# A change to a kernel

A Trainium2 kernel in raw Bass. Each change is traced through the code before it is run; then its result is given, and at the end why.

## The inputs

From the reference program:

~~~python
kernel_name = 'mk_gnn_preln_d4_gnn_r16_0a44e4'
~~~

The reference program's inputs, by name, type and shape:

~~~text
x: float32 [6250, 128]
src: int32 [200000]
dst: int32 [200000]
edge_type_8: int32 [200000]
edge_weight1: float32 [200000, 1]
L0_gnn_W: float32 [128, 256]
L0_gnn_b: float32 [128]
L1_gnn_W1: float32 [128, 128]
L1_gnn_b1: float32 [128]
L1_gnn_W2: float32 [128, 1]
L1_gnn_b2: float32 [1]
L1_gnn_W4: float32 [128, 128]
L1_gnn_b4: float32 [128]
L2_gnn_Wp: float32 [128, 128]
L2_gnn_bp: float32 [128]
L2_gnn_Wl: float32 [128, 128]
L2_gnn_bl: float32 [128]
L2_gnn_Wr: float32 [128, 128]
L3_gnn_weight: float32 [8, 128, 128]
L3_gnn_loop_weight: float32 [128, 128]
~~~

## The kernel

This version passes the check below. Parts that the changes do not touch are left out, as marked.

~~~python
import concourse.bass as bass
from concourse import mybir
from concourse.alu_op_type import AluOpType as ALU
from contextlib import ExitStack
import itertools
ACT = mybir.ActivationFunctionType
AXX = mybir.AxisListType.X
F32, I32, U32, BF16 = mybir.dt.float32, mybir.dt.int32, mybir.dt.uint32, mybir.dt.bfloat16
P = 128
TPG = 4
WIN = 64
CH = 4
# ... lines 13 to 18 left out
PACK = 2
PACK_SHARE = 1168 / 1563
LATE_TURN, LATE_ADD = 5, 3
BUNDLE = 128
SPARE_COLS = 8
OFF_LOAD = 8
PACKS3 = ((4, 36), (2, 76), (1, 148))
WIN3, SLOTS3, NQ3 = 2, 16, 3
HEAD_END, HEAD_WIN, HEAD_SPAN, HEAD_BATCH = 66, 16, 11, 4
# ... lines 28 to 30 left out
MULTIPLY_STEP = 7
H_FIRST, H_VECTOR = 4, 4
KEYS3_TURNS = {3: "keys3_rows", 6: "keys3_spread", 9: "keys3_keys", 13: "keys3_total", 15: "keys3_outside"}
EARLY = 2
# ... lines 35 to 41 stand in the diff
    def __init__(self, handle):
        self.handle, self.value = handle, 0
    def up(self, by=1):
        self.value += by
        return self.value
def gnn_program(nc, ins, out):
# ... lines 48 to 55 left out
    ng = -(-nt // TPG)
    nr = -(-nt // P)
    npt = int(PACK_SHARE * nt + 1e-6) // TPG * TPG
    npg = npt // TPG
    npk = npt // PACK
    needed = [-(-(39 * (k + 1) * PACK * P + 4 * n_edges) // (2 * n_edges)) for k in range(npk)]
    bundles = []
    while not bundles or bundles[-1][-1] < npk - 1:
        k0 = bundles[-1][-1] + 1 if bundles else 0
# ... lines 65 to 71 stand in the diff
    wmax = max(width_of)
    w_sections = [(k, k + sum(1 for _ in itertools.takewhile(lambda w: w == width_of[k], width_of[k:])), width_of[k])
                  for k in range(npk) if k == 0 or width_of[k - 1] != width_of[k]]
    off_cols = 144
    off_rows = -(-npk // off_cols)
# ... lines 77 to 101 left out
    g_sections = [(v, v + sum(1 for k in itertools.takewhile(lambda k: k == g_keys[v], g_keys[v:])), *g_keys[v])
                  for v in range(len(g_keys)) if v == 0 or g_keys[v - 1] != g_keys[v]]
    chunk_at = [next((u for u, members in enumerate(bundles) if n_nodes * (members[0] * PACK) ** 2 >= ((c + m) * P + MARGIN) * nt * nt), None)
                if (c + m) * P <= floors[g_bundle_of[npg]] else None for c, m in chunks]
    ceiling = min(npad, -(-(n_nodes * npt * npt // (nt * nt) + MARGIN) // (CH * P)) * CH * P)
    u_floors = [max([0] + [(c + m) * P for (c, m), r in zip(chunks, chunk_at) if r is not None and r <= u])
                for u in range(len(bundles))]
# ... lines 109 to 114 stand in the diff
    packs3 = [(t, n) for k, (n, end) in enumerate(PACKS3) for t in range(PACKS3[k - 1][1] if k else 0, end, n)]
    pack3_of = {t0 + j: k for k, (t0, n) in enumerate(packs3) for j in range(n)}
    per3 = SLOTS3 // WIN3
# ... lines 118 to 122 left out
    with ExitStack() as ctx:
# ... lines 124 to 139 left out
        counts = h[:, :, :].rearrange("p b f -> p (b f)").bitcast(BF16).rearrange("p (s q w) -> p s q w", s=2, w=BUNDLE)
# ... lines 141 to 159 left out
        col_node = sb("col_node", [P, len(bundles)])
# ... lines 161 to 164 left out
        for words in (3 * TPG * P, 2 * TPG * P, 2 * P):
# ... lines 166 to 209 left out
        key = sb("key", [P, npt])
        key3 = key[:, 0:nth]
        rest0 = key[:, 0:2 * CH * P].rearrange("p (s b f) -> p s b f", s=2, f=P)
        wsum = sb("wsum", [BUNDLE, P + 2])
        gsum = sb("gsum", [P, P + 2])
        sum3 = wsum[:, 0:P]
# ... lines 216 to 222 stand in the diff
        pairs_at = [v.bitcast(BF16) for v in pair_words]
        onehb = oneh_words[:, 0:NONE * TPG * P // 2].bitcast(BF16).rearrange("p (s t w) -> p s t w", s=NONE, w=P)
        onesb = sb("onesb", [P, P], BF16)
# ... lines 226 to 237 left out
        ones = sb("ones", [P, P])
        iota_b = sb("iota_b", [P, P])
        iota_p = sb("iota_p", [P, 1])
        iota_p2 = sb("iota_p2", [P, 1])
# ... lines 242 to 265 left out
        s_prep = sem("s_prep")
        s_prepT = sem("s_prepT")
# ... lines 268 to 297 left out
        s_cev = sem("s_cev")
# ... lines 299 to 324 left out
        s_rows = sem("s_rows")
# ... lines 326 to 329 left out
        s_lo = sem("s_lo")
# ... lines 331 to 335 left out
        gen_sems = [{k: ctx.enter_context(nc.semaphore(f"g{layer}_{k}")) for k in
# ... lines 337 to 368 left out
        def bcast(v, m):
# ... lines 370 to 372 left out
        plan = []
# ... lines 374 to 382 left out
        win, n_bias = {}, {}
# ... lines 384 to 429 left out
        def plan_split(layer, c, m, ready, slot=None):
# ... lines 431 to 446 left out
        def plan_splits(todo):
            parts = [plan_split(2, c, m, split_ready[c], k % 3) for k, (c, m) in enumerate(todo)]
# ... lines 449 to 616 left out
        def plan_edges_in():
# ... lines 618 to 620 left out
            for v in range(len(edge_maps)):
                for b0 in range(0, nr, CH):
                    k, free = take_bank()
                    turned_at, copied = s_prepT.up(), s_prep.up()
                    plan.append(("edges_turn", dict(v=v, b0=b0, m=min(CH, nr - b0), bank=k, free=free, flt=n_flt,
                                                    turned=turned_at, copied=copied)))
# ... lines 627 to 633 stand in the diff
            plan.append(("weights", dict()))
            n_turned.extend((s_prepT.up(), s_prep.up()) for _ in turned)
            for _ in range(EDGES_ROUND - WEIGHTS_ROUND):
                yield
            for k, _ in enumerate(plan_edges_in()):
                if k == -(-nr // CH):
                    win["turned"], win["dst"] = s_prep.value, s_prep.up(len(sections) + len(g_sections))
# ... lines 641 to 643 left out
            win["start"], win["rows"] = s_prep.value, s_rows.up(n_rows)
            yield
            win["base"] = s_prep.value
            plan.append(("sources", win))
            win["src"] = s_prep.up(4 + len(w_sections))
# ... lines 649 to 657 stand in the diff
        win["all"] = s_prep.up()
        plan.append(("windows", win))
        for k in win["banks"]:
            give_bank(k, s_prep, win["prep"])
# ... lines 662 to 664 left out
        def plan_heads(rel):
# ... lines 666 to 668 left out
            def scatter(g, one, row):
# ... lines 670 to 673 left out
                plan.append(("scatter_h", dict(g=g, slot=g % NSLOT, bank=e % 3, first=first, last=last, one=one, row=row,
                                               copy=n_copy.get(e - 3, 0), put=n_put.get(e - 3, 0))))
                if last:
                    k, at = e // HEAD_BATCH, e % HEAD_BATCH
# ... lines 678 to 683 left out
            def finish(k):
                members = head_batches[k]
# ... lines 686 to 713 left out
        def plan_edges(layer):
# ... lines 715 to 790 left out
            def plan_packs(t_lo, t_hi, nqs):
# ... lines 792 to 796 left out
                def count(i):
# ... lines 798 to 802 left out
                    for b, q0 in enumerate(range(0, nb, per_bank)):
                        q1 = min(nb, q0 + per_bank)
# ... lines 805 to 808 left out
                        st["parts"].append((bank, q0, q1, n_cev.get(bank, 0) if start else 0, signals, s_count.value))
                    n_cnt[i] = s_count.value
                    plan.append(("count", st))
                    if stop:
                        j = k - bundles[u][0]
# ... lines 814 to 820 stand in the diff
                            plan.append(("store", dict(u=u, cev=s_cev.value)))
                            h_store[u % 2] = s_cst[u % 2].up(16)
                running = iter(())
# ... lines 824 to 856 left out
            def plan_dense3():
# ... lines 858 to 876 left out
                for i in range(nt3 + NQ3 - 1):
# ... lines 878 to 883 left out
                    if t >= 0:
# ... lines 885 to 890 left out
                        if t == t0 + n - 1:
                            n_cev3[k] = s_cev3.up()
                            plan.append(("evict3", dict(place=(k % per3) * w3, bank=2 * (k % 2), half=half, done=n_cnt3[t],
                                                        mult=n_mult.get(u - 1, 0) if k % per3 == 0 else 0)))
# ... lines 895 to 932 left out
            plan.append(("edges_begin", dict(layer=layer, tabh=s_tabh.value, tab=[s.value for s in s_tab], node=s_node.value,
                                             relu=s_relu.value, hT=s_hT.value, mm=s_mm.value, h=s_h.value, sub=s_sub.value,
                                             lo=s_lo.value)))
# ... lines 936 to 970 left out
            for turn in range(turns):
# ... lines 972 to 976 left out
                for waiting, n_ready in ((by_group, first_bundle + len(n_gadd)), (by_pack, len(n_added))):
                    if free and waiting and len(running) < (0, 1, 2, 2)[layer] and n_ready >= waiting[0][0]:
                        _, i, c, m = waiting.pop(0)
# ... lines 980 to 1073 left out
        def general_vector(e, layer, sums, lo, hi, in_packs):
            q = gen_sems[layer]
            idx = tables[layer][1]
            with e.Fori(lo, hi) as g:
                cols = bass.ds(g * TPG, TPG)
# ... lines 1079 to 1101 left out
                if layer == 1:
# ... lines 1103 to 1108 left out
                    e.tensor_reduce(out=zed[:, 0, :], in_=gen_pd, axis=AXX, op=ALU.add).then_inc(q["z"], 1)
# ... lines 1110 to 1146 left out
        def general_tensor(e, layer, sums):
            q = gen_sems[layer]
            at = P if layer == 1 else 0
# ... lines 1150 to 1159 left out
        def sync_program(sp):
# ... lines 1161 to 1180 left out
            for kind, st in plan:
# ... lines 1182 to 1185 left out
                elif kind == "park":
# ... lines 1187 to 1189 left out
                    sp.wait_ge(s_rows.handle, win["rows"])
# ... lines 1191 to 1196 left out
                elif kind == "store":
                    u = st["u"]
                    sp.wait_ge(s_cev.handle, st["cev"])
                    sp.dma_start(cnt_d[u, :, :], counts[:, u % 2, :, :].rearrange("p q w -> p (q w)")).then_inc(s_cst[u % 2].handle, 16)
# ... lines 1201 to 1228 left out
                elif kind == "split_lo":
                    c, m = st["c"], st["m"]
                    sp.wait_ge(s_lo.handle, st["lo"])
# ... lines 1232 to 1245 left out
                elif kind == "edges_begin" and st["layer"] == 2:
# ... lines 1247 to 1249 left out
                    sp.wait_ge(s_lo.handle, st["lo"])
# ... lines 1251 to 1256 left out
                elif kind == "fetch_window":
                    g, v = st["g"], st["v"]
                    sl, m = g % 3, tiles[g]
                    if st["first"]:
# ... lines 1261 to 1264 left out
                        sp.dma_start(pwin[:, v % 2, :], tab_pb[bass.ds(start, P), :]).then_inc(s_pw[v % 2].handle, 16)
# ... lines 1266 to 1279 left out
        def gpsimd_program(pool):
            pool.memset(ident[:, :], 0.0).then_inc(s_const.handle, 1)
            pool.memset(ones[:, :], 1.0).then_inc(s_const.handle, 1)
            pool.memset(onesb[:, :], 1.0).then_inc(s_const.handle, 1)
# ... lines 1284 to 1294 left out
            for kind, st in plan:
# ... lines 1296 to 1306 left out
                elif kind == "edges_begin":
# ... lines 1308 to 1311 left out
                    if st["layer"] == 2:
                        pool.wait_ge(s_lo.handle, st["lo"])
# ... lines 1314 to 1355 left out
        def scalar_program(act):
# ... lines 1357 to 1362 left out
            for kind, st in plan:
                if kind == "weights":
                    act.wait_ge(s_wgt.handle, n_wgt)
                elif kind == "edges_begin" and st["layer"] == 0:
                    act.wait_ge(s_mm.handle, st["mm"])
                    act.wait_ge(s_tabh.handle, st["tabh"])
                    act.wait_ge(s_sub.handle, st["sub"])
                    for k in range(2):
# ... lines 1371 to 1377 stand in the diff
                        act.wait_ge(s_prep.handle, win[seen])
                        act.activation(scratch[:, a:b], iota_b[:, 0:1].to_broadcast([P, b - a]), ACT.Relu, scale=0.0
                                       ).then_inc(s_zero.handle, 1)
                elif kind == "inside":
                    kept = 3 * rblk + 4 * npt
# ... lines 1383 to 1407 left out
                elif kind == "turn":
# ... lines 1409 to 1412 left out
                    act.copy(hT_at_slot[slot][:, 0:m * P], turn_banks[slot][:, 0:m * P]).then_inc(s_hT.handle, 1)
                elif kind == "p_out":
# ... lines 1415 to 1419 left out
                    act.copy(stage[:, slot, 0:m, :], v).then_inc(s_relu.handle, 1)
# ... lines 1421 to 1425 left out
                elif kind == "rel":
# ... lines 1427 to 1430 left out
                    act.copy(stage_rel[:, sl, 0:half], node_banks[st["bank"][0]][:, 0:half]).then_inc(s_relu.handle, 1)
# ... lines 1432 to 1460 left out
                elif kind in ("split_hi", "split_mid", "split_lo"):
                    c, m = st["c"], st["m"]
                    rest = (rest0 if st["layer"] == 0 else rest2)[:, st["slot"], 0:m, :]
                    if kind == "split_hi":
                        act.wait_ge((s_h if st["layer"] == 0 else s_relu).handle, st["ready"])
                        act.copy(h3[:, c:c + m, 0:P], h[:, c:c + m, :]).then_inc(s_part.handle, 1)
                    elif kind == "split_mid":
                        act.wait_ge(s_sub.handle, st["sub"])
                        act.copy(h3[:, c:c + m, P:2 * P], rest).then_inc(s_part.handle, 1)
                    else:
# ... lines 1471 to 1477 stand in the diff
                    off = act.snap(off_regs[k % OFF_LOAD], min_val=0, max_val=BUNDLE - w)
                    if k == 0:
                        act.wait_ge(s_clean.handle, 2)
# ... lines 1481 to 1483 left out
                        act.wait_ge(s_cst[slot].handle, st["store"])
                    if st["before"]:
                        act.wait_ge(s_cev.handle, st["before"])
# ... lines 1487 to 1494 stand in the diff
                    if st["turn"]:
                        act.wait_ge(s_turn.handle, st["turn"])
                    act.copy(wsum[0:width, 0:P + 1], ps[st["bank"]][0:width, 2 * P:3 * P + 1]).then_inc(s_wlo.handle, 1)
                elif kind == "evict3":
                    act.wait_ge(s_count3.handle, st["done"])
                    if st["mult"]:
                        act.wait_ge(s_mult3.handle, st["mult"])
# ... lines 1502 to 1505 left out
                elif kind == "sum3":
                    act.wait_ge(s_mult3.handle, st["mult"])
                    if st["rels_free"]:
                        act.wait_ge(s_rels3.handle, st["rels_free"])
                    act.copy(sum3[:, 0:st["width"]], ps[4][:, 0:st["width"]]).then_inc(s_sum3.handle, 1)
                elif kind == "out3":
# ... lines 1512 to 1514 left out
                    act.copy(out3[0:st["slots"], :], ps[4][0:st["slots"], P:2 * P]).then_inc(s_out3.handle, 1)
                elif kind == "far_out":
# ... lines 1517 to 1520 left out
                    at = 0 if st["layer"] == 1 else 2 * P
                    act.copy(gsum[:, 0:n_part], far_banks[st["v"] % 2][:, at:at + n_part]).then_inc(s_glo.handle, 1)
                elif kind == "heads_begin":
                    act.wait_ge(s_node.handle, st["node"])
                elif kind == "sum_h":
                    at = st["at"] * P
# ... lines 1527 to 1529 left out
                    act.copy(sums_head[:, st["half"], at:at + P], far3_banks[st["bank"]][:, 0:P]).then_inc(s_hsum.handle, 1)
# ... lines 1531 to 1549 left out
        def vector_program(dve):
# ... lines 1551 to 1555 left out
            for kind, st in plan:
                if kind == "weights":
                    for (_, dstv), (turned_at, _) in zip(turned, n_turned):
                        dve.wait_ge(s_prepT.handle, turned_at)
                        dve.tensor_copy(dstv[:, :], ps_t[1][:, 0:P]).then_inc(s_prep.handle, 1)
                    dve.wait_ge(s_wgt.handle, n_wgt)
                elif kind == "edges_f32":
# ... lines 1563 to 1568 left out
                    dve.scalar_tensor_tensor(out=f_rel, in0=f_src, scalar=float(n_rel), in1=f_rel,
                                             op0=ALU.mult, op1=ALU.add).then_inc(s_prep.handle, 1)
                elif kind == "edges_turn":
                    b0, m = st["b0"], st["m"]
                    dve.wait_ge(s_prepT.handle, st["turned"])
# ... lines 1574 to 1596 left out
                elif kind == "ln_scale":
# ... lines 1598 to 1601 left out
                    dve.scalar_tensor_tensor(out=nmr[:, c:c + m], in0=mv[:, c:c + m, 0], scalar=-1.0,
                                             in1=rstd[:, c:c + m], op0=ALU.mult, op1=ALU.mult).then_inc(s_ln.handle, 1)
# ... lines 1604 to 1642 left out
                    dve.tensor_copy(stage_rel[:, sl, half:2 * half], node_banks[st["bank"][1]][:, 0:half]
                                    ).then_inc(s_node.handle, 1)
# ... lines 1645 to 1648 left out
                    dve.tensor_copy(to[:, c:c + m], node_banks[st["bank"]][:, 0:m]).then_inc(s_node.handle, 1)
# ... lines 1650 to 1687 left out
                elif kind in ("split_hi", "split_mid"):
                    c, m = st["c"], st["m"]
                    rest = (rest0 if st["layer"] == 0 else rest2)[:, st["slot"], 0:m, :]
                    if kind == "split_hi":
                        if st["free"]:
                            dve.wait_ge(s_lo.handle, st["free"])
# ... lines 1694 to 1734 left out
                elif kind == "add_h":
                    e, at = st["e"], P + st["j"] * HEAD_WIN
# ... lines 1737 to 1740 left out
                    dve.tensor_tensor(out=a, in0=a, in1=far3_banks[st["bank"]][:, at:at + HEAD_WIN], op=ALU.add
                                      ).then_inc(s_add.handle, 1)
# ... lines 1743 to 1775 left out
                elif kind == "far_out" and st["layer"] != 1:
                    bank = far_banks[st["v"] % 2]
                    dve.wait_ge(s_glo.handle, st["lo"])
# ... lines 1779 to 1814 left out
                    dve.tensor_tensor(out=wsum[0:width, 0:P], in0=ps[st["bank"]][0:width, P:2 * P], in1=wsum[0:width, 0:P], op=ALU.add
                                      ).then_inc(s_wev.handle, 1)
                    dve.wait_ge(s_wev.handle, st["wmid"])
                    dve.tensor_tensor(out=wsum[0:width, 0:P], in0=ps[st["bank"]][0:width, 0:P], in1=wsum[0:width, 0:P], op=ALU.add
                                      ).then_inc(s_wev.handle, 1)
# ... lines 1820 to 1836 left out
                elif kind == "hidden":
# ... lines 1838 to 1842 left out
                    dve.tensor_tensor(out=v, in0=v, in1=rows_hp[st["slot"]][:, 0:m, 0:P], op=ALU.subtract
                                      ).then_inc(s_diff.handle, 1)
# ... lines 1845 to 1847 left out
                    dve.scalar_tensor_tensor(out=hid[:, sl, 0:m * P].rearrange("p (t f) -> p t f", f=P), in0=v, scalar=0.0,
                                             in1=bcast(w2, m), op0=ALU.max, op1=ALU.mult).then_inc(s_hid.handle, 1)
# ... lines 1850 to 1863 left out
                        last.then_inc(s_onecol.handle, 1)
                    dve.drain().then_inc(s_gen.handle, 1)
        n_words = 5 * npt + ng * TPG
# ... lines 1867 to 1873 stand in the diff
        def window_rows():
            return (scratch[0:1, row_at[1]:row_at[2]], scratch[0:1, row_at[6]:row_at[7]].bitcast(BF16),
                    scratch[0:1, row_at[3]:row_at[4]].bitcast(I32))
        def vector_rows(dve, st):
            gd = dst_rel[:, 0:ng * TPG].rearrange("p (g t) -> p g t", t=TPG)
            first = dst_rel[:, 0:npt].rearrange("p (k t) -> p k t", t=PACK)[0:1, :, 0]
            bundle_row = scratch[0:1, row_at[2]:row_at[3]]
            dve.wait_ge(s_prep.handle, st["turned"])
            for u0, u1, n_p, floor in sections:
                a, b = bundles[u0][0], bundles[u0][0] + (u1 - u0) * n_p
                dve.tensor_scalar(bundle_row[:, u0:u1], first[:, a:b].rearrange("p (u n) -> p u n", n=n_p)[:, :, 0],
                                  float(ceiling - P), float(floor), ALU.min, ALU.max).then_inc(s_prep.handle, 1)
            for v0, v1, n_g, floor in g_sections:
                a, b = g_bundles[v0][0], g_bundles[v0][0] + (v1 - v0) * n_g
                dve.tensor_scalar(bundle_row[:, len(bundles) + v0:len(bundles) + v1],
                                  gd[0:1, a:b, 0].rearrange("p (v n) -> p v n", n=n_g)[:, :, 0], float(npad - P), float(floor),
                                  ALU.min, ALU.max).then_inc(s_prep.handle, 1)
# ... lines 1891 to 1912 stand in the diff
                                bundle_row[:, len(bundles) + v0:len(bundles) + v1].unsqueeze(2).to_broadcast([1, v1 - v0, n_g])
                                ).then_inc(s_rows.handle, 1)
            for u0, u1, n_p, floor in sections:
                pool.tensor_tensor(out=by_bundle(offset, u0, u1, n_p), in0=by_bundle(first, u0, u1, n_p),
                                  in1=bundle_row[:, u0:u1].unsqueeze(2).to_broadcast([1, u1 - u0, n_p]), op=ALU.subtract
                                  ).then_inc(s_rows.handle, 1)
            pool.memset(wrong[:, 0:1], 0.0).then_inc(s_rows.handle, 1)
            pool.memset(pack_row[:, 0:1], 0.0).then_inc(s_rows.handle, 1)
# ... lines 1921 to 1945 stand in the diff
                              ).then_inc(s_rows.handle, 1)
            pool.tensor_scalar(offset, offset, BUNDLE - 1.0, None, ALU.min).then_inc(s_rows.handle, 1)
            n += 3
            pool.wait_ge(s_rows.handle, n)
            pool.tensor_tensor(out=offset, in0=offset, in1=reach, op=ALU.subtract).then_inc(s_rows.handle, 1)
            n += 1
            for a, b in folds:
                pool.tensor_tensor(out=wrong[:, 0:b - a], in0=wrong[:, 0:b - a], in1=wrong[:, a:b], op=ALU.add).then_inc(s_rows.handle, 1)
                n += 1
# ... lines 1955 to 1961 stand in the diff
            n += 2
            assert n == n_rows
        def vector_sources(dve, st):
            u_blk, u_row = (words[:, k * npt:(k + 1) * npt].bitcast(U32) for k in range(2))
            f_blk, wvec = (words[:, k * npt:(k + 1) * npt] for k in (2, 3))
# ... lines 1967 to 1969 left out
            dve.tensor_scalar(u_blk, idx_src[:, 0:npt], 7, None, ALU.logical_shift_right).then_inc(s_prep.handle, 1)
            dve.tensor_scalar(u_row, idx_src[:, 0:npt], P - 1, None, ALU.bitwise_and).then_inc(s_prep.handle, 1)
            for a, b, w in w_sections:
                dve.memset(wvec[:, a * PACK:b * PACK], float(w)).then_inc(s_prep.handle, 1)
# ... lines 1974 to 1977 left out
        def vector_windows(dve, st):
            half = 512 * PACK
            gd = dst_rel[:, 0:ng * TPG].rearrange("p (g t) -> p g t", t=TPG)
            pd = dst_rel[:, 0:npt].rearrange("p (k t) -> p k t", t=PACK)
            u_blk = words[:, 0:npt].bitcast(U32)
# ... lines 1983 to 1992 stand in the diff
            dve.tensor_tensor(out=key[:, half:npt].rearrange("p (k t) -> p k t", t=PACK), in0=pd[:, 512:npk, :],
                              in1=high_bank[:, 0:npk - 512].unsqueeze(2).to_broadcast([P, npk - 512, PACK]), op=ALU.subtract
                              ).then_inc(s_prep.handle, 1)
            dve.tensor_tensor(out=until_k[:, 0:511, :], in0=pd[:, 0:511, :],
                              in1=low_bank[:, 1:512].unsqueeze(2).to_broadcast([P, 511, PACK]), op=ALU.is_le
# ... lines 1998 to 2001 left out
            dve.memset(until_k[:, npk - 1:npk, :], 1.0).then_inc(s_prep.handle, 1)
            n += 7
            dve.wait_ge(s_prep.handle, n)
            dve.tensor_tensor(out=gd, in0=gd, in1=group_bank[:, 0:ng].unsqueeze(2).to_broadcast([P, ng, TPG]),
                              op=ALU.subtract).then_inc(s_prep.handle, 1)
            dve.tensor_scalar(win_node[:, :], group_bank[:, 0:ng], iota_p[:, 0:1], None, ALU.add).then_inc(s_prep.handle, 1)
            dve.scalar_tensor_tensor(out=f_in, in0=key[:, :], scalar=0.0, in1=until, op0=ALU.is_ge, op1=ALU.mult
# ... lines 2009 to 2031 stand in the diff
            gd = dst_rel[:, 0:ng * TPG].rearrange("p (g t) -> p g t", t=TPG)
            gi = words[:, 5 * npt:n_words].rearrange("p (g t) -> p g t", t=TPG)
            n = st["prep"]
            dve.scalar_tensor_tensor(out=gi, in0=gd, scalar=float(P), in1=gi, op0=ALU.is_lt, op1=ALU.mult
# ... lines 2036 to 2039 left out
            dve.wait_ge(s_prepT.handle, st["total"])
# ... lines 2041 to 2043 left out
        def rows3():
            at = 9 * nt3
            return tmp_words[0:1, at:at + nt3], tmp_words[0:1, at + nt3:at + nt3 + len(bundles3) * SLOTS3]
        def heads_row():
            at = 10 * nt3 + len(bundles3) * SLOTS3 + nth - nt3
# ... lines 2049 to 2051 left out
        def vector_keys3_rows(dve):
            first_row, first_col = rows3()
            n_packs = len(packs3)
            at = 8 * nt3
# ... lines 2056 to 2104 left out
        def vector_keys3_keys(dve, st):
            idx, u_rel, u_blk, u_row = (tmp_words[:, k * nt3:(k + 1) * nt3].bitcast(U32) for k in range(4))
            f_rel, f_blk, f_key, f_in = (tmp_words[:, k * nt3:(k + 1) * nt3] for k in range(4, 8))
# ... lines 2108 to 2132 left out
            dve.tensor_scalar(key3[:, 0:nt3], f_rel, 1.0, None, ALU.subtract).then_inc(s_key3.handle, 1)
# ... lines 2134 to 2151 left out
            dve.tensor_scalar(key3[:, nt3:nth], head_key, 1.0, None, ALU.subtract).then_inc(s_key3.handle, 1)
            dve.drain().then_inc(s_key3.handle, 1)
        def vector_self_add(dve, st):
# ... lines 2155 to 2158 left out
            if layer == 0:
                if st["bias"]:
                    dve.wait_ge(s_bias0.handle, st["bias"])
                else:
                    dve.wait_ge(s_h.handle, st["read"])
                    dve.tensor_tensor(out=xc, in0=xc, in1=bcast(bias0, m), op=ALU.add).then_inc(s_node.handle, 1)
                    dve.wait_ge(s_node.handle, st["first"])
                dve.tensor_tensor(out=xc, in0=v, in1=xc, op=ALU.add).then_inc(s_node.handle, 1)
            elif layer == 1:
                dve.tensor_tensor(out=v, in0=v, in1=bcast(bias4, m), op=ALU.add).then_inc(s_node.handle, 1)
# ... lines 2169 to 2175 left out
            elif layer == 2:
                dve.wait_ge(s_cnt.handle, st["sums"])
                dve.tensor_tensor(out=rself[:, c:c + m, :], in0=v, in1=bcast(biasl, m), op=ALU.add).then_inc(s_node.handle, 1)
# ... lines 2179 to 2182 left out
        def vector_post(dve, st):
# ... lines 2184 to 2194 left out
            elif layer == 1:
# ... lines 2196 to 2201 left out
                dve.tensor_tensor(out=xc, in0=xc, in1=v, op=ALU.subtract).then_inc(s_node.handle, 1)
# ... lines 2203 to 2218 left out
        def tensor_program(pe):
            pe.wait_ge(s_const.handle, n_const)
            for kind, st in plan:
                if kind == "weights":
                    pe.wait_ge(s_wgt.handle, n_wgt)
                    copied = 0
                    for (srcv, _), (_, n) in zip(turned, n_turned):
                        if copied:
                            pe.wait_ge(s_prep.handle, copied)
                        pe.transpose(ps_t[1][:, 0:P], srcv, ident[:, :]).then_inc(s_prepT.handle, 1)
                        copied = n
                    pe.wait_ge(s_prep.handle, copied)
                elif kind == "edges_turn":
# ... lines 2232 to 2234 left out
                        pe.wait_ge(st["free"][0].handle, st["free"][1])
                    for j in range(m):
                        blk = edge_maps[st["v"]][0][:, (b0 + j) * P:(b0 + j + 1) * P]
# ... lines 2238 to 2257 stand in the diff
                    pe.wait_ge(s_prep.handle, st["inside"])
                    pe.matmul(ps[1][:, 0:1], ones[:, :], n_inside[:, :], start=True, stop=True).then_inc(s_prepT.handle, 1)
                    pe.wait_ge(s_prep.handle, st["all"])
# ... lines 2261 to 2310 left out
                elif kind == "edges_begin":
# ... lines 2312 to 2314 left out
                    if st["layer"] in (0, 2):
                        pe.wait_ge(s_lo.handle, st["lo"])
# ... lines 2317 to 2326 left out
                elif kind == "keys3_total":
                    pe.wait_ge(s_key3.handle, st["rows"] + 3)
                    pe.matmul(ps[3][:, 384:385], ones[:, :], n_inside3[:, :], start=True, stop=True).then_inc(s_key3T.handle, 1)
# ... lines 2330 to 2338 left out
                elif kind == "mult3":
                    q0, q1, width = st["q0"], st["q1"], st["width"]
# ... lines 2341 to 2350 left out
                elif kind == "rels3":
                    pe.wait_ge(s_sum3.handle, st["sum"])
# ... lines 2353 to 2367 left out
                elif kind == "scatter_h":
# ... lines 2369 to 2371 left out
                    if st["first"]:
                        if st["copy"]:
                            pe.wait_ge(s_hsum.handle, st["copy"])
# ... lines 2375 to 2380 left out
                elif kind == "rels_h":
                    pe.wait_ge(s_hsum.handle, st["copy"])
# ... lines 2383 to 2406 left out
                elif kind == "far_turn":
                    bank = far_banks[st["v"] % 2]
                    if st["layer"] == 1:
                        pe.wait_ge(s_glo.handle, st["lo"])
# ... lines 2411 to 2417 left out
                elif kind == "count":
                    i, w, start, stop = st["i"], st["w"], st["start"], st["stop"]
                    pe.wait_ge(s_pair.handle, st["pair"])
                    for bank, q0, q1, evicted, signals, _ in st["parts"]:
                        if evicted:
                            pe.wait_ge(s_cev.handle, evicted)
# ... lines 2424 to 2427 left out
                elif kind == "pack_mm":
                    u, width, q0, q1 = st["u"], st["width"], st["q0"], st["q1"]
                    n_part = 3 * P + 1 if st["sums"] == 2 else 3 * P
                    if q0 == 0:
                        if st["layer"] == 0:
                            pe.wait_ge(s_cev.handle, st["cev"])
# ... lines 2434 to 2493 left out
~~~

## The check

Each version is built for the chip and then run in the instruction-level simulator with its race detector on. The run must end, and the outputs must be finite and agree with the reference within bounds. A version can fail by a data race, a semaphore race, a deadlock, NaN or inf, wrong values, a read of memory that it has not written, or a refusal by the build. The simulator fills memory that was never written with NaN and refuses most reads of bytes that still belong to an earlier tile.

## Change 1, to the kernel above

~~~diff
--- before.py
+++ after.py
@@ -35,7 +35,7 @@
 NQS = 7
 NSR = 7
 NQS_TURNED = 3
-N_PREP = 22
+N_PREP = 25
 WEIGHTS_ROUND, EDGES_ROUND = 4, 5
 EPS_LN, EPS_NORM = 1e-5, 1e-12
 class Sem:
@@ -65,7 +65,6 @@
         n = max([m for m in range(1, npk - k0 + 1)
                  if -(-n_nodes * PACK * PACK * ((k0 + m - 1) ** 2 - k0 ** 2) // (nt * nt)) + needed[k0 + m - 1] - 1 + SPARE_COLS + m <= BUNDLE] + [1])
         bundles.append(list(range(k0, k0 + n)))
-    main_cols = [BUNDLE - len(members) for members in bundles]
     n_bun = len(bundles)
     bundle_of = {k: u for u, members in enumerate(bundles) for k in members}
     width_of = needed[:npk]
@@ -109,6 +108,8 @@
     forms = [(len(members), floor) for members, floor in zip(bundles, u_floors)]
     sections = [(u, u + sum(1 for f in itertools.takewhile(lambda f: f == forms[u], forms[u:])), *forms[u]) for u in range(n_bun)
                 if u == 0 or forms[u - 1] != forms[u]]
+    runs = [(u, u + sum(1 for _ in itertools.takewhile(lambda m: len(m) == len(bundles[u]), bundles[u:]))) for u in range(n_bun)
+            if u == 0 or len(bundles[u - 1]) != len(bundles[u])]
     folds = [(npk + 2 * n_bun + 1 >> 1, npk + 2 * n_bun)]
     while folds[-1][0] > 1:
         folds.append((folds[-1][0] + 1 >> 1, folds[-1][0]))
@@ -216,7 +217,7 @@
         out3 = gsum[0:SLOTS3, 0:P]
         oneh = sb("oneh", [P, NONE_F, TPG, P])
         oneh_words = oneh[:, :, :, :].rearrange("p s t w -> p (s t w)")
-        base_row = oneh_words[0:1, 0:ng + 2 * n_bun]
+        base_row = oneh_words[0:1, 0:ng + n_bun]
         at_pairs = NONE * TPG * P // 2
         pair_words.append(oneh_words[:, at_pairs:at_pairs + n_key // 2])
         assert at_pairs + n_key // 2 <= NONE_F * TPG * P
@@ -627,7 +628,7 @@
                     give_bank(k, s_prep, copied)
                     yield
         n_dstf = s_dstf.up(16)
-        n_rows = len(g_sections) + len(w_sections) + 5 * len(sections) + len(folds) + 19
+        n_rows = len(g_sections) + len(w_sections) + 5 * len(sections) + len(folds) + 18
         def plan_setup():
             for _ in range(WEIGHTS_ROUND):
                 yield
@@ -649,9 +650,9 @@
         interleave([plan_setup()] + [plan_pre(0, i, c, m) for i, (c, m) in enumerate(chunks)])
         plan.append(("park", dict(turned=win["start"], done=s_park.up(16 * 2))))
         win["banks"], win["free"] = zip(*(take_bank() for _ in range(4)))
-        win["bcast"], win["cols"] = s_prepT.up(), s_prepT.up()
+        win["cols"], win["bcast"] = s_prepT.up(), s_prepT.up()
         plan.append(("spread", win))
-        win["prep"] = s_prep.up(N_PREP - 4)
+        win["prep"] = s_prep.up(N_PREP - 4 + len(runs))
         win["lo"] = s_lo.value
         win["inside"] = s_prep.up(2)
         win["total"] = s_prepT.up()
@@ -814,7 +815,7 @@
                         before = s_cev.value
                         for bank, *_ in st["parts"]:
                             n_cev[bank] = s_cev.up()
-                        plan.append(("evict", dict(k=k, w=w, slot=u % 2, extra=main_cols[u] + j, parts=st["parts"], before=before,
+                        plan.append(("evict", dict(k=k, w=w, slot=u % 2, parts=st["parts"], before=before,
                                                    pack=n_pk.get(u - 2, 0) if j == 0 else 0,
                                                    store=s_cst[u % 2].value if j == 0 else 0)))
                         if k == bundles[u][-1]:
@@ -1371,7 +1372,7 @@
                         act.activation(counts[:, k, :, :], iota_b[:, :].unsqueeze(1).to_broadcast([P, nb, BUNDLE]),
                                        ACT.Relu, scale=0.0).then_inc(s_clean.handle, 1)
                     act.wait_ge(s_dstf.handle, n_dstf)
-                    act.wait_ge(s_prepT.handle, win["cols"])
+                    act.wait_ge(s_prepT.handle, win["bcast"])
                     act.wait_ge(s_off.handle, n_off)
                     kept = 3 * rblk + 4 * npt
                     for seen, a, b in (("start", 0, 3 * rblk), ("prep", 3 * rblk, kept)):
@@ -1471,7 +1472,7 @@
                         act.wait_ge(s_sub.handle, st["sub2"])
                         act.copy(h3[:, c:c + m, 2 * P:3 * P], rest).then_inc(s_lo.handle, 1)
                 elif kind == "evict":
-                    k, w, slot, extra = st["k"], st["w"], st["slot"], st["extra"]
+                    k, w, slot = st["k"], st["w"], st["slot"]
                     if k % OFF_LOAD == 0:
                         n, row, col = min(OFF_LOAD, npk - k), 1 + k // off_cols, k % off_cols
                         act.load(off_regs[0:n], base_words[row:row + 1, col:col + n])
@@ -1487,8 +1488,7 @@
                     for bank, q0, q1, _, _, done in st["parts"]:
                         v = ps[2 + bank][:, 0:(q1 - q0) * w].rearrange("p (q w) -> p q w", w=w)
                         act.wait_ge(s_count.handle, done)
-                        act.copy(counts[:, slot, q0:q1, bass.ds(off, w - 1)], v[:, :, 1:w])
-                        act.copy(counts[:, slot, q0:q1, extra:extra + 1], v[:, :, 0:1]).then_inc(s_cev.handle, 1)
+                        act.copy(counts[:, slot, q0:q1, bass.ds(off, w)], v).then_inc(s_cev.handle, 1)
                 elif kind == "pack_out":
                     width = st["width"]
                     act.wait_ge(s_pack.handle, st["pack"])
@@ -1867,7 +1867,7 @@
         words = scratch[:, 3 * rblk:3 * rblk + n_words]
         assert 3 * rblk + n_words <= 2 * npad
         row_at = list(itertools.accumulate((npk + 2 * n_bun, npk, len(bundles) + len(g_bundles), off_rows * off_cols, n_bun, 2,
-                                            n_bun * BUNDLE // 2), initial=0))
+                                            npk // 2), initial=0))
         assert row_at[-1] <= 3 * rblk
         at_rows = 2 * rblk + 3 * P
         assert at_rows + 2 * npk <= HP_FIRST * hp_words
@@ -1891,22 +1891,20 @@
         def gpsimd_rows(pool, st):
             gd = dst_rel[:, 0:ng * TPG].rearrange("p (g t) -> p g t", t=TPG)
             pd = dst_rel[:, 0:npt].rearrange("p (k t) -> p k t", t=PACK)
-            pack_row, col_row, off_int = window_rows()
+            pack_row, start_row, off_int = window_rows()
             wrong, bundle_row, room, total = (scratch[0:1, row_at[k]:row_at[k + 1]] for k in (0, 2, 4, 5))
             offset, reach = (spare[0:1, at_rows + k * npk:at_rows + (k + 1) * npk] for k in range(2))
-            begin, covered = (base_row[:, ng + k * n_bun:ng + (k + 1) * n_bun] for k in range(2))
-            cols = col_row.rearrange("p (u c) -> p u c", c=BUNDLE)
+            covered = base_row[:, ng:ng + n_bun]
             first = pd[0:1, :, 0]
             n = 0
             def by_bundle(row, u0, u1, n_p):
                 a = bundles[u0][0]
                 return row[:, a:a + (u1 - u0) * n_p].rearrange("p (u n) -> p u n", n=n_p)
             pool.wait_ge(s_prep.handle, st["dst"])
-            pool.memset(col_row, -1.0).then_inc(s_rows.handle, 1)
             for a, b, w in w_sections:
                 pool.memset(reach[:, a:b], float(w - 1)).then_inc(s_rows.handle, 1)
             for u0, u1, n_p, floor in sections:
-                pool.memset(room[:, u0:u1], float(BUNDLE - n_p)).then_inc(s_rows.handle, 1)
+                pool.memset(room[:, u0:u1], BUNDLE - 1.0).then_inc(s_rows.handle, 1)
             for v0, v1, n_g, _ in g_sections:
                 a, b = g_bundles[v0][0], g_bundles[v0][0] + (v1 - v0) * n_g
                 pool.tensor_copy(base_row[:, a:b].rearrange("p (v n) -> p v n", n=n_g),
@@ -1921,25 +1919,33 @@
             pool.memset(off_int, 0).then_inc(s_rows.handle, 1)
             pool.tensor_tensor(out=wrong[:, 1:npk], in0=first[:, 1:npk], in1=first[:, 0:npk - 1], op=ALU.subtract
                               ).then_inc(s_rows.handle, 1)
-            n += 5 + len(w_sections) + 2 * len(sections) + len(g_sections)
+            n += 4 + len(w_sections) + 2 * len(sections) + len(g_sections)
+            pool.wait_ge(s_rows.handle, n)
+            for u0, u1, n_p, floor in sections:
+                at = by_bundle(offset, u0, u1, n_p)
+                pool.tensor_scalar(wrong[:, npk + u0:npk + u1], at[:, :, 0], 0.0, None, ALU.is_lt).then_inc(s_rows.handle, 1)
+            n += len(sections)
+            pool.wait_ge(s_rows.handle, n)
+            for u0, u1, n_p, floor in sections:
+                at = by_bundle(offset, u0, u1, n_p)
+                pool.tensor_tensor(out=at, in0=at, in1=iota_b[0:1, 0:n_p].unsqueeze(1).to_broadcast([1, u1 - u0, n_p]), op=ALU.add
+                                  ).then_inc(s_rows.handle, 1)
+            n += len(sections)
             pool.wait_ge(s_rows.handle, n)
             for u0, u1, n_p, floor in sections:
                 at, near = by_bundle(offset, u0, u1, n_p), by_bundle(reach, u0, u1, n_p)
-                pool.tensor_copy(begin[:, u0:u1], at[:, :, 0]).then_inc(s_rows.handle, 1)
                 pool.tensor_tensor(out=covered[:, u0:u1], in0=at[:, :, n_p - 1], in1=near[:, :, n_p - 1], op=ALU.add
                                   ).then_inc(s_rows.handle, 1)
-                pool.tensor_copy(cols[:, u0:u1, BUNDLE - n_p:BUNDLE], at).then_inc(s_rows.handle, 1)
             pool.tensor_tensor(out=pack_row[:, 1:npk], in0=wrong[:, 1:npk], in1=reach[:, 0:npk - 1], op=ALU.subtract
                               ).then_inc(s_rows.handle, 1)
-            n += 3 * len(sections) + 1
+            n += len(sections) + 1
             pool.wait_ge(s_rows.handle, n)
             pool.tensor_scalar(wrong[:, 0:npk], wrong[:, 0:npk], 0.0, None, ALU.is_lt).then_inc(s_rows.handle, 1)
-            pool.tensor_scalar(wrong[:, npk:npk + n_bun], begin, 0.0, None, ALU.is_lt).then_inc(s_rows.handle, 1)
             pool.tensor_tensor(out=wrong[:, npk + n_bun:npk + 2 * n_bun], in0=covered, in1=room, op=ALU.subtract
                               ).then_inc(s_rows.handle, 1)
             pool.tensor_scalar(pack_row, pack_row, 0.0, None, ALU.is_gt).then_inc(s_rows.handle, 1)
             pool.tensor_tensor(out=offset, in0=offset, in1=reach, op=ALU.add).then_inc(s_rows.handle, 1)
-            n += 5
+            n += 4
             pool.wait_ge(s_rows.handle, n)
             pool.tensor_tensor(out=wrong[:, 0:npk], in0=wrong[:, 0:npk], in1=pack_row, op=ALU.add).then_inc(s_rows.handle, 1)
             pool.tensor_scalar(wrong[:, npk + n_bun:npk + 2 * n_bun], wrong[:, npk + n_bun:npk + 2 * n_bun], 0.0, None, ALU.is_gt
@@ -1955,7 +1961,8 @@
                 pool.wait_ge(s_rows.handle, n)
             pool.tensor_scalar(total[:, 1:2], wrong[:, 0:1], 4.0 * npad, None, ALU.mult).then_inc(s_rows.handle, 1)
             pool.tensor_scalar(off_int[:, 0:npk], offset, 0.0, None, ALU.max).then_inc(s_rows.handle, 1)
-            n += 2
+            pool.tensor_scalar(start_row[:, 0:npk], offset, 0.0, None, ALU.max).then_inc(s_rows.handle, 1)
+            n += 3
             pool.wait_ge(s_rows.handle, n)
             pool.tensor_scalar(pack_row, first, total[:, 1:2], None, ALU.add).then_inc(s_rows.handle, 1)
             pool.tensor_copy(base_bint[:, :], bundle_row).then_inc(s_rows.handle, 1)
@@ -1983,10 +1990,30 @@
             until, f_blk, wvec, f_in = (words[:, k * npt:(k + 1) * npt] for k in (1, 2, 3, 4))
             until_k = until.rearrange("p (k t) -> p k t", t=PACK)
             gi = words[:, 5 * npt:5 * npt + ng * TPG].rearrange("p (g t) -> p g t", t=TPG)
+            n_begun = words[:, 5 * npt:5 * npt + n_bun]
             group_bank, low_bank, high_bank, col_bank = (node_banks[k] for k in st["banks"])
             n = st["src"] - 2
+            dve.wait_ge(s_lo.handle, st["lo"])
+            dve.wait_ge(s_prepT.handle, st["cols"])
+            begun = f_in[:, 0:npk]
+            dve.tensor_scalar(begun[:, 0:512], col_bank[:, 0:512], iota_p[:, 0:1], None, ALU.is_le).then_inc(s_prep.handle, 1)
+            dve.tensor_scalar(begun[:, 512:npk], high_bank[:, npk - 512:2 * (npk - 512)], iota_p[:, 0:1], None, ALU.is_le
+                              ).then_inc(s_prep.handle, 1)
+            dve.wait_ge(s_prep.handle, n + 4)
+            for u0, u1 in runs:
+                n_p = len(bundles[u0])
+                a = bundles[u0][0]
+                dve.tensor_reduce(out=n_begun[:, u0:u1], in_=begun[:, a:a + (u1 - u0) * n_p].rearrange("p (u n) -> p u n", n=n_p),
+                                  axis=AXX, op=ALU.add).then_inc(s_prep.handle, 1)
+            n += 2 + len(runs)
+            dve.wait_ge(s_prep.handle, n + 2)
+            dve.tensor_scalar(col_node[:, :], n_begun, -1.0, iota_p2[:, 0:1], ALU.mult, ALU.add).then_inc(s_prep.handle, 1)
+            n += 1
+            dve.wait_ge(s_prep.handle, n + 2)
+            dve.scalar_tensor_tensor(out=col_node[:, :], in0=n_begun, scalar=1.0, in1=col_node[:, :],
+                                     op0=ALU.is_ge, op1=ALU.mult).then_inc(s_prep.handle, 1)
+            n += 1
             dve.wait_ge(s_prepT.handle, st["bcast"])
-            dve.wait_ge(s_lo.handle, st["lo"])
             dve.tensor_tensor(out=key[:, 0:half].rearrange("p (k t) -> p k t", t=PACK), in0=pd[:, 0:512, :],
                               in1=low_bank[:, 0:512].unsqueeze(2).to_broadcast([P, 512, PACK]), op=ALU.subtract
                               ).then_inc(s_prep.handle, 1)
@@ -2009,23 +2036,20 @@
                                      ).then_inc(s_prep.handle, 1)
             dve.tensor_tensor(out=u_blk.bitcast(F32), in0=key[:, :], in1=wvec, op=ALU.is_lt).then_inc(s_prep.handle, 1)
             dve.tensor_tensor(out=f_blk, in0=f_blk, in1=wvec, op=ALU.mult).then_inc(s_prep.handle, 1)
-            dve.wait_ge(s_prepT.handle, st["cols"])
-            begin, covered = (group_bank[:, ng + k * n_bun:ng + (k + 1) * n_bun] for k in range(2))
-            dve.tensor_scalar(col_node[:, :], begin, iota_p[:, 0:1], iota_p2[:, 0:1], ALU.is_le, ALU.mult).then_inc(s_prep.handle, 1)
+            dve.scalar_tensor_tensor(out=col_node[:, :], in0=group_bank[:, ng:ng + n_bun], scalar=iota_p[:, 0:1], in1=col_node[:, :],
+                                     op0=ALU.is_ge, op1=ALU.mult).then_inc(s_prep.handle, 1)
             n += 6
             dve.wait_ge(s_prep.handle, n)
-            dve.scalar_tensor_tensor(out=col_node[:, :], in0=covered, scalar=iota_p[:, 0:1], in1=col_node[:, :],
-                                     op0=ALU.is_gt, op1=ALU.mult).then_inc(s_prep.handle, 1)
+            dve.tensor_scalar(col_node[:, :], col_node[:, :], 1.0, None, ALU.subtract).then_inc(s_prep.handle, 1)
             dve.tensor_tensor(out=f_in, in0=f_in, in1=u_blk.bitcast(F32), op=ALU.mult).then_inc(s_prep.handle, 1)
             dve.scalar_tensor_tensor(out=key[:, :], in0=f_blk, scalar=1.0, in1=key[:, :], op0=ALU.add, op1=ALU.add
                                      ).then_inc(s_prep.handle, 1)
             dve.wait_ge(s_prep.handle, n + 3)
             dve.tensor_tensor(out=key[:, :], in0=key[:, :], in1=f_in, op=ALU.mult).then_inc(s_prep.handle, 1)
             dve.tensor_scalar(gi, gd, 0.0, None, ALU.is_ge).then_inc(s_prep.handle, 1)
-            dve.tensor_tensor(out=col_node[:, :], in0=col_node[:, :], in1=col_bank[:, 0:n_bun], op=ALU.add).then_inc(s_prep.handle, 1)
-            dve.wait_ge(s_prep.handle, n + 6)
+            dve.wait_ge(s_prep.handle, n + 5)
             dve.tensor_scalar(key[:, :], key[:, :], 1.0, None, ALU.subtract).then_inc(s_prep.handle, 1)
-            n += 7
+            n += 6
             assert n == st["prep"]
             dve.wait_ge(s_prep.handle, n)
         def vector_inside(dve, st):
@@ -2238,20 +2262,19 @@
                         last = pe.transpose(bank[:, j * P:(j + 1) * P], blk, ident[:, :])
                     last.then_inc(s_prepT.handle, 1)
                 elif kind == "spread":
-                    pack_row, col_row, _ = window_rows()
+                    pack_row, start_row, _ = window_rows()
                     group_bank, low_bank, high_bank, col_bank = (node_banks[k] for k in st["banks"])
                     pe.wait_ge(s_rows.handle, st["rows"])
                     for free in st["free"]:
                         if free:
                             pe.wait_ge(free[0].handle, free[1])
+                    pe.matmul(col_bank[:, 0:512], onesb[0:1, :], start_row[:, 0:512], start=True, stop=True)
+                    pe.matmul(high_bank[:, npk - 512:2 * (npk - 512)], onesb[0:1, :], start_row[:, 512:npk], start=True, stop=True)
+                    pe.matmul(high_bank[:, 0:npk - 512], ones[0:1, :], pack_row[:, 512:npk], start=True, stop=True
+                              ).then_inc(s_prepT.handle, 1)
                     pe.matmul(low_bank[:, 0:512], ones[0:1, :], pack_row[:, 0:512], start=True, stop=True)
-                    pe.matmul(high_bank[:, 0:npk - 512], ones[0:1, :], pack_row[:, 512:npk], start=True, stop=True)
-                    pe.matmul(group_bank[:, 0:ng + 2 * n_bun], ones[0:1, :], base_row[:, :], start=True, stop=True
+                    pe.matmul(group_bank[:, 0:ng + n_bun], ones[0:1, :], base_row[:, :], start=True, stop=True
                               ).then_inc(s_prepT.handle, 1)
-                    for u in range(n_bun):
-                        last = pe.matmul(col_bank[:, u:u + 1], col_row[:, u * BUNDLE:(u + 1) * BUNDLE], onesb[0:1, 0:1],
-                                         start=True, stop=True)
-                    last.then_inc(s_prepT.handle, 1)
                 elif kind == "windows":
                     pe.wait_ge(s_prep.handle, st["prep"])
                 elif kind == "inside":
~~~

### Trace

**Step 1, the hunks in order.**
- `N_PREP` goes 22 to 25; `main_cols` is removed; `runs` groups consecutive bundles of equal length.
- `base_row` shrinks to `ng + n_bun`; `n_rows` has 18 for 19.
- `win["cols"]` now precedes `win["bcast"]` on `s_prepT`; `win["prep"]` gains `len(runs)`.
- `evict` loses `extra`; one ACT copy of w columns replaces two. ACT's wait before zeroing `scratch` moves from `cols` to `bcast`.
- `row_at[6:8]` becomes `npk // 2` words, named `start_row` (BF16).
- `gpsimd_rows` adds `iota_b` to `offset`, computes the begin test earlier, drops `begin` and `cols`, and writes `start_row`.
- `vector_windows` adds `begun`, `n_begun` and a new `col_node` chain, and drops the old one.
- PE `spread` replaces the per-bundle column matmuls with two bf16 broadcasts into `col_bank` and `high_bank`.

**Step 2, column layout.** Old: pack j put nodes first+1 onward at `off` and its first node at `main_cols[u]+j`. New: all w nodes sit at off = first − base + j. Example with w=5: pack 0 has first=0 and takes columns 0..4. Pack 1 has first=4 and gets off=5, columns 5..9. Shared node 4 is at column 4 and again at column 5, so neither copy is lost.

Could a gap appear? The `wrong` test flags first[k+1] − first[k] > reach = w−1, so the offset difference is at most w and the columns stay contiguous. With first[1]=2, pack 1 starts at 3 and overwrites pack 0's columns 3 and 4, which stand for nodes past pack 1's first; with sorted destinations they hold zero. `needed` does not decrease with k, so a later pack reaches at least as far.

**Step 3, column to node.** The old main region gave `iota_p2` + (−1) for column p, holding relative node p+1, so `iota_p2` is p+2. The new chain gives p+2 − n_begun, times (n_begun ≥ 1), times (covered ≥ p), minus 1. For j = n_begun−1 that is p−j, the right node. In the example p=5 gives n_begun=2 and node 4. Columns before the first start, or past covered, give −1 as before. `covered` = off + w − 1 is inclusive, hence the change from `is_gt` to `is_ge`. `room` is 127, so covered > 127 is flagged.

**Step 4, bounds of the dynamic slice.** `offset` is clamped by `min(offset+reach, 127) − reach`, at most 128−w, then by max 0. The snap allows 0..`BUNDLE - w`, and `bass.ds(off, w)` ends at or before 128. The bundle rule, span + needed − 1 + 8 + m ≤ 128, already leaves m columns for the j shift.

**Step 5, Pool increments.** First group: one `memset` of `col_row` is gone, so 5 becomes 4. The loops then give len(sections) three times, plus 1; then 4, 3, 1, folds, 3, 2. Constants: 4+1+4+3+1+3+2 = 18. Sections: 2+1+1+1 = 5. Both match `n_rows`, so `assert n == n_rows` holds.

**Step 6, Pool hazards.** The sign test reads `at[:, :, 0]` after a wait on the subtraction. The in-place add waits for that test. `covered` waits for the add. `offset + reach` waits for `covered`. Each dependency has a `wait_ge(s_rows...)` between. Is `iota_b` ordered before this read? Pool waits `s_prep` at `st["dst"]`, reached by DVE through `s_prepT` from PE, which began with `pe.wait_ge(s_const.handle, n_const)`. The lines that write `iota_b` are left out; that chain covers it if it is counted there. Shapes [1, u1−u0, n_p] agree, and all operands are SBUF.

**Step 7, start_row.** `npt` is a multiple of 4, so `npk` is even and npk//2 words hold npk bf16 values. Every element is written by the `tensor_scalar` max. Values are integers 0..127, exact in bf16. The PE waits on `s_rows` before reading.

**Step 8, PE banks.** With the npt = 1168 suggested by `PACK_SHARE`, npk is 584: `col_bank[:, 0:512]` fills one 2 KiB bank. `high_bank` gets 72:144 and then 0:72. Does the second `start=True` damage the first half? The Trainium skill's PSUM page says the flag clears written bits over the bank, not data, and neither range is accumulated later. Matmuls complete in program order, so the increment on the third covers all three. `low_bank` and `group_bank` follow with the second increment, matching cols then bcast.

**Step 9, DVE counting.** On entry total = n+2, where n = src−2. Two `begun` writes make n+4, which is waited on. With R = len(runs), the reduces give n+4+R; after `n += 2 + len(runs)` the wait n+2 is that total. The next two col_node writes each keep total = n+2, and the second waits for the first. The old block takes n+7, consuming those two pending plus five operations. Six more follow, then 3, 2, 1. The sum is 2+R+2+5+6+6 = 21+R, equal to `N_PREP - 4 + len(runs)`. The assert closes it: −2+2+R+1+1+7+6+6 = 21+R past src.

**Step 10, DVE memory.** `begun` uses `f_in`, at 4*npt; the printed sources slices cover 0..4*npt, so they do not meet it. `f_in` is rewritten only after the n+7 wait. `n_begun` lies in the `gi` area, and `gi` is written after its last reader has been waited on. `wait(cols)` precedes the reads of `col_bank` and `high_bank`; `wait(bcast)` precedes the `low_bank` and `group_bank` reads. Concurrent PE writes then touch other banks. Each vector instruction has at most one PSUM tensor. `-1.0` beside pointer `iota_p2` is an immediate beside a [P,1] scalar, which the engine takes. The reduce views match, since a run has equal bundle lengths.

**Step 11, evict and zeroing.** Successive evictions overlap in columns; `act.wait_ge(s_cev.handle, st["before"])` waits for all earlier ones. The single copy carries the `s_cev` increment that each part expects. ACT's zeroing waits for `bcast`, the later PE increment, so all `scratch` row reads by PE are complete. Waiting on the old name `cols` would have been too early.

**Step 12, weighing.** Mapping, counts and bank order agree. The riskiest new access is the DVE read of `high_bank` at 72:144, closed by `dve.wait_ge(s_prepT.handle, st["cols"])` with the increment on the third matmul. What remains is left-out code around `iota_b` and the `scratch` aliases. The forecast is a pass.

Verdict before the run: it passes the check (chance of passing: 86 in 100).

### Result

The version passed the check.

## Why change 1 passed

A near version failed with a data race:

~~~text
PsumBankConflict: PSUM bank conflict (core 0): DVE READ(ps3) and the earlier PE WRITE(ps3) both use PSUM bank 3, partitions 0-31, and nothing orders them: the earlier instruction is PE instruction #159 and engine DVE is only synchronized with PE instructions through #157.
Prior Instruction I-50144 :  PE Matmult out=[dt.float32@ps3_set:[[512, 128], [1, 72]]] in=[dt.float32@acc_set+1170:[[12544, 1], [1, 72]], dt.float32@ones_set:[[128, 1], [1, 128]]] start_tensor_calc=True stop_tensor_calc=True tile_size=(32, 128) tile_position=(0, 0) 
[cut]
~~~

From that version to this one:

~~~diff
--- before.py
+++ after.py
@@ -1373,5 +1373,5 @@
                                        ACT.Relu, scale=0.0).then_inc(s_clean.handle, 1)
                     act.wait_ge(s_dstf.handle, n_dstf)
-                    act.wait_ge(s_prepT.handle, win["cols"])
+                    act.wait_ge(s_prepT.handle, win["bcast"])
                     act.wait_ge(s_off.handle, n_off)
                     kept = 3 * rblk + 4 * npt
@@ -2270,8 +2270,8 @@
                             pe.wait_ge(free[0].handle, free[1])
                     pe.matmul(col_bank[:, 0:512], onesb[0:1, :], start_row[:, 0:512], start=True, stop=True)
-                    pe.matmul(high_bank[:, npk - 512:2 * (npk - 512)], onesb[0:1, :], start_row[:, 512:npk], start=True, stop=True
+                    pe.matmul(high_bank[:, npk - 512:2 * (npk - 512)], onesb[0:1, :], start_row[:, 512:npk], start=True, stop=True)
+                    pe.matmul(high_bank[:, 0:npk - 512], ones[0:1, :], pack_row[:, 512:npk], start=True, stop=True
                               ).then_inc(s_prepT.handle, 1)
                     pe.matmul(low_bank[:, 0:512], ones[0:1, :], pack_row[:, 0:512], start=True, stop=True)
-                    pe.matmul(high_bank[:, 0:npk - 512], ones[0:1, :], pack_row[:, 512:npk], start=True, stop=True)
                     pe.matmul(group_bank[:, 0:ng + n_bun], ones[0:1, :], base_row[:, :], start=True, stop=True
                               ).then_inc(s_prepT.handle, 1)
~~~

The easiest place to break was PSUM sharing in `spread`. `high_bank` takes two matmuls: `start_row` into `[:, npk - 512:2 * (npk - 512)]` and `pack_row` into `[:, 0:npk - 512]`. After `dve.wait_ge(s_prepT.handle, st["cols"])`, DVE reads the first range. This version issues both matmuls before the first increment, which sits on the second of them, so no later PE write touches that bank.

The near version incremented after the `start_row` matmul and issued the `pack_row` one two matmuls later. The message fits: DVE was synchronized through #157, the write was #159, its output is `[1, 72]` and its operand is `ones_set`. The ranges are disjoint. The rule is by bank and 32-partition quadrant, from the PSUM page and from the message.

The near diff also moves ACT's zeroing wait from `win["cols"]` to `win["bcast"]`. At `cols`, PE may still have to read `pack_row`, which lies in `scratch[:, 0:3 * rblk]`. With the old wait a second race is likely, but the message does not show it (not run separately).

The new column map also holds: column p gets p + 2 − n_begun − 1, masked by `is_ge` on both tests. The increments recount to 21 + len(runs), equal to `N_PREP - 4 + len(runs)`.

The trace in hindsight. The forecast was right. Steps 8, 10 and 12 decided it: the increment on the third matmul covers both writes to `high_bank`, and what PE still writes goes to other banks. Step 11 rightly found the `cols` wait too early for the zeroing. The 584 packs assumed in step 8 are confirmed by the 72 columns in the message. Step 6 rested on left-out lines for the writer of `iota_b`, and step 12 left the `scratch` aliases open. The pass settles both for the simulator; a chip run is not run.

To carry over. When a change splits a group of matmuls over two semaphore increments, check that every write to a PSUM bank precedes the increment its first reader waits on, or that PE waits for that reader before the later write, even for disjoint columns, and that whoever clears the source rows waits for the later increment.
